# A change to a kernel

A Trainium2 kernel in raw Bass. Each change is traced through the code before it is run; then its result is given, and at the end why.

## The kernel

This version passes the check below. Parts that the changes do not touch are left out, as marked.

~~~python
import math
from contextlib import ExitStack
import concourse.bass as bass
from concourse import mybir
from concourse.alu_op_type import AluOpType as ALU
F32 = mybir.dt.float32
BF16 = mybir.dt.bfloat16
F16 = mybir.dt.float16
ACT = mybir.ActivationFunctionType
X = mybir.AxisListType.X
P = 128
D = 256
C = D // P
# ... lines 14 to 18 left out
PARTS = 3
ROWS = 6 * DK
NE = 8
DE = 128
HID = 1024
HC = HID // P
HALF = HID // 2
ACT_SCALE = 2.0 ** 10
TAP_SCALE = 2.0 ** 13
# ... lines 28 to 47 left out
def lay_out(nc, ctx, net):
    def sb(name, shape, dt=F32):
        return ctx.enter_context(nc.sbuf_tensor(name, shape, dt))
    net.bank = [ctx.enter_context(nc.psum_tensor(f"bank{i}", [P, 512], F32)) for i in range(8)]
    nb = net.nb
    net.x = sb("x_all", [P, nb, D])
    net.moments = sb("moments_all", [P, nb, 2])
    net.var_eps = sb("var_eps_all", [P, nb, 1])
    net.rstd = sb("rstd_all", [P, nb, 1])
    net.minus_half = sb("minus_half", [P, nb, 1])
    net.wT = sb("wT", [P, 8, C, D])
    net.w1T = sb("w1T", [P, C, HID], BF16)
    net.w2T = sb("w2T", [P, HC, D], BF16)
    net.w_dequant = sb("w_dequant", [P, 2])
    net.conv_w = sb("conv_w", [P, C, 3, 2, HID], F16)
    net.conv_bias = sb("conv_bias", [P, HID], BF16)
    net.half_scale = sb("half_scale", [P, 1])
    net.half_scale_127 = sb("half_scale_127", [P, 1])
    net.rel = sb("rel", [P, 2 * P], BF16)
    net.bias_col = sb("bias_col", [P, C, 4])
    net.bias_row = sb("bias_row", [P, 4, D])
    net.prob_bias = sb("prob_bias", [P, 1])
    net.id_f = sb("id_f", [P, P])
    net.id_b = sb("id_b", [P, P], BF16)
    net.ones_b = sb("ones_b", [P, P], BF16)
    net.pick = sb("pick", [PARTS * H, H, P], BF16)
def prepare(nc, net, ins):
    with ExitStack() as ctx:
        def sb(name, shape, dt=F32):
            return ctx.enter_context(nc.sbuf_tensor(name, shape, dt))
        sem = Semaphores(nc, "w")
# ... lines 79 to 83 left out
        w_scale = sb("w_scale", [P, 2])
# ... lines 85 to 117 left out
        nb = net.nb
# ... lines 119 to 283 left out
def project(nc, net, layer, with_context, ins):
# ... lines 285 to 291 left out
    with ExitStack() as ctx:
        def sb(name, shape, dt=F32):
            return ctx.enter_context(nc.sbuf_tensor(f"{tag}_{name}", shape, dt))
        sem = Semaphores(nc, tag)
        normed = sb("normed", [P, 2, 2, D])
        ctx_in = sb("ctx_in", [P, 2, 2, D])
        xT = sb("xT", [P, 2, C, 2 * P])
        cT = sb("cT", [P, 2, C, 2 * P])
        parts = [sb(f"parts{j}", [P, 2, PARTS, C * 2 * P], BF16) for j in range(nj)]
# ... lines 301 to 307 left out
        xT_copied = sem("xT_copied")
# ... lines 309 to 323 left out
        bank_x, bank_c = net.bank[0], net.bank[1]
        bank_j = net.bank[2:2 + nj]
        bank_v = net.bank[5:7]
        with nc.Block() as block:
# ... lines 328 to 366 left out
            def _(v):
                def norm(p, u, first):
                    if not first:
                        v.wait_ge(xT_done, p - 1)
                    for s in range(2):
                        i = nc.vector.tensor_scalar(normed[:, u, s, :], at(net.x, 2 * p + s), at(net.moments[:, :, 0:1], 2 * p + s),
                                                    at(net.rstd, 2 * p + s), ALU.subtract, ALU.mult)
                    i.then_inc(normed_ready, 1)
# ... lines 375 to 477 left out
            def _(pe):
                def turn(p, u, first, loads):
                    pe.wait_ge(normed_ready, p + 1)
                    if not first:
                        pe.wait_ge(xT_copied, p)
                    for c in range(C):
                        for s in range(2):
                            i = nc.tensor.transpose(bank_x[:, (c * 2 + s) * P:(c * 2 + s + 1) * P],
                                                    normed[:, u, s, c * P:(c + 1) * P], net.id_f[:, :])
                    i.then_inc(xT_done, 1)
                    if with_context:
                        if not first:
                            pe.wait_ge(cT_copied, p)
                        pe.wait_ge(ctx_loaded[u], 16 * loads)
                        for c in range(C):
                            for s in range(2):
                                i = nc.tensor.transpose(bank_c[:, (c * 2 + s) * P:(c * 2 + s + 1) * P],
                                                        ctx_in[:, u, s, c * P:(c + 1) * P], net.id_f[:, :])
                        i.then_inc(cT_done, 1)
# ... lines 497 to 542 left out
def ge(engine, semaphore, value):
    if not (isinstance(value, int) and value <= 0):
        engine.wait_ge(semaphore, value)
# ... lines 546 to 548 left out
        engine.nop(nofuse=True)
def attend(nc, net, layer):
    tag = f"a{layer}"
    nb = net.nb
    pos = layer == 1
    m_out = 4 * layer + 3
    with ExitStack() as ctx:
        def sb(name, shape, dt=F32):
            return ctx.enter_context(nc.sbuf_tensor(f"{tag}_{name}", shape, dt))
        sem = Semaphores(nc, tag)
# ... lines 559 to 597 left out
        out_done = sem("out_done")
        x_biased = sem("x_biased")
        x_added = sem("x_added")
# ... lines 601 to 625 left out
        with nc.Block() as block:
# ... lines 627 to 656 left out
            def active(k, u, t):
                static = isinstance(k, int)
                return (not static or k < nb, not static or 1 <= k <= nb, not static or k >= 2)
            @block.tensor
            def _(pe):
# ... lines 662 to 670 left out
                def turn(k, u, q):
                    pe.wait_ge(added, 4 * k + q + 1)
                    ge(pe, max_done, 4 * k + q)
                    for n in range(4):
                        i = nc.tensor.transpose(bank_turn[:, n * P:(n + 1) * P], s_T[:, u % 2, 4 * q + n, :], net.id_f[:, :])
                    i.then_inc(turned, 1)
# ... lines 677 to 728 left out
                def slot(k, u, t):
# ... lines 730 to 798 left out
                pipeline(pe, nb, slot)
            @block.scalar
            def _(act):
                def copy_positions(p, g, f):
# ... lines 803 to 805 left out
                    nc.scalar.activation(pos_T[:, g, f * fill:(f + 1) * fill, :].rearrange("p i n -> p (i n)"), bank_pos[:, :],
                                         ACT.Copy).then_inc(pos_copied, 1)
# ... lines 808 to 819 left out
                def low_waits_before(engine, m, q):
                    if not (isinstance(m, int) and m == 0):
                        low_waits(engine, m - 1, q)
                def slot(k, u, t):
                    do_s, do_e, do_o = active(k, u, t)
# ... lines 825 to 828 left out
                    if do_e:
                        act.wait_ge(rows_done, m + 1)
                        ge(act, shifted, 4 * m - 4)
                        nc.scalar.activation(neg_rows[:, (u - 1) % 2, :], rows_ps, ACT.Copy).then_inc(rows_copied, 1)
# ... lines 833 to 837 left out
                    if do_o:
                        act.wait_ge(attnT_done, n + 1)
                        ge(act, out_done, n)
                        nc.scalar.activation(attnT[:, :, :].rearrange("p c t -> p (c t)"), bank_misc[:, 0:D], ACT.Copy).then_inc(attnT_copied, 1)
# ... lines 842 to 854 left out
                pipeline(act, nb, slot)
            @block.gpsimd
            def _(pool):
                def negative_parts(k, u):
# ... lines 859 to 864 left out
                    nc.gpsimd.tensor_tensor(neg_rest[:, :], neg_max[:, b, :], a, ALU.subtract).then_inc(neg_step, 1)
# ... lines 866 to 868 left out
                    nc.gpsimd.tensor_tensor(c, neg_rest[:, :], bb, ALU.subtract).then_inc(neg_ready, 1)
                def slot(k, u, t):
                    do_s, do_e, do_o = active(k, u, t)
                    if do_o:
                        n = k - 2
                        ge(pool, x_added, n - 1)
                        nc.gpsimd.tensor_tensor(x_bias[:, u % 2, :], at(net.x, n), net.bias_row[:, 2 * layer + 1, :], ALU.add).then_inc(x_biased, 1)
                    for q in range(QUADS):
                        if do_s and q == (3 if pos else 2):
                            negative_parts(k, u)
                        if do_e and LOW[q] == "pool":
                            make_low(nc.gpsimd, pool, k - 1, u, q)
                pipeline(pool, nb, slot)
# ... lines 882 to 885 left out
            def _(v):
                def quad(ap, q):
                    return ap[:, 4 * q:4 * q + 4, :]
                def maximum(k, u, q):
# ... lines 890 to 893 left out
                    nc.vector.tensor_reduce(neg_max[:, u % 2, 4 * q:4 * q + 4], src, X, ALU.max, negate=True).then_inc(max_done, 1)
                def add_positions(k, u, q, pair):
# ... lines 896 to 899 left out
                    nc.vector.tensor_tensor(quad(s_T[:, u % 2, :, :], q), bank_s[q % 2][:, :].rearrange("p (h t) -> p h t", h=4),
                                            pos_T[:, u // 2, :, :].rearrange("p i (h b) -> p b h i", b=2)[:, u % 2, 4 * q:4 * q + 4, :],
                                            ALU.add).then_inc(added, 1)
                def add_shift(m, u, q):
# ... lines 904 to 906 left out
                    nc.vector.tensor_tensor(z, bank_t[q % 2][:, :].rearrange("p (h t) -> p h t", h=4), z, ALU.add).then_inc(z_ready, 1)
                def normalise(n):
                    v.wait_ge(pv_done, n + 1)
                    out = bank_pv[:, 0:H * VW].rearrange("p (h w) -> p h w", w=VW)
                    nc.vector.reciprocal(sums[:, :], out[:, :, DK]).then_inc(recip, 1)
                    v.wait_ge(recip, n + 1)
                    ge(v, attnT_done, n)
                    nc.vector.tensor_tensor(attn[:, :].rearrange("p (h w) -> p h w", w=DK), out[:, :, 0:DK],
                                            sums[:, :].unsqueeze(2).to_broadcast([P, H, DK]), ALU.mult).then_inc(attn_ready, 1)
                def add_output(n, u):
                    v.wait_ge(out_done, n + 1)
                    v.wait_ge(x_biased, n + 1)
                    nc.vector.tensor_tensor(at(net.x, n), bank_misc[:, 0:D], x_bias[:, u % 2, :], ALU.add).then_inc(x_added, 1)
                def statistics(n):
                    apart(v, x_added, n + 1)
# ... lines 922 to 928 left out
                def slot(k, u, t):
                    do_s, do_e, do_o = active(k, u, t)
# ... lines 931 to 981 left out
                pipeline(v, nb, slot)
                v.wait_ge(stats_ready, nb)
                nc.vector.tensor_scalar(net.var_eps[:, :, 0], net.moments[:, :, 1], LN_EPS, None, ALU.add).then_inc(var_ready, 1)
                v.wait_ge(var_ready, 1)
        sem.release()
def experts(nc, net, ins):
    nb = net.nb
    with ExitStack() as ctx:
        def sb(name, shape, dt=F32):
            return ctx.enter_context(nc.sbuf_tensor(f"m_{name}", shape, dt))
        sem = Semaphores(nc, "m")
        NC = NE + C
# ... lines 994 to 1003 stand in the diff
        tap_scale = sb("tap_scale", [P, 2])
        tap_step = sb("tap_step", [P, 3])
        taps_high = sb("taps_high", [P, HID, 3], F16)
        taps_low = sb("taps_low", [P, HID, 3], F16)
        bias_all = sb("bias_all", [P, HID])
        bias_parts = sb("bias_parts", [P, PARTS, HID], BF16)
        acts = sb("acts", [P, NC, P])
        actsT = sb("actsT", [P, NC, P])
        top = sb("top", [P, 8])
        neg_top = sb("neg_top", [P, 1])
        expd = sb("expd", [P, NE])
        exp_sum = sb("exp_sum", [P, 1])
        recip = sb("recip", [P, 1])
        prob = sb("prob", [P, 16])
        best = sb("best", [P, 8])
        left = sb("left", [P, 16])
        coef = sb("coef", [P, 2, NE])
        stats = sb("stats", [P, 6])
        agg = sb("agg", [P, 2])
        loaded = sem("loaded")
        filled = sem("filled")
        normed_ready = sem("normed_ready")
        taps_loaded = sem("taps_loaded")
        tap_scaled = sem("tap_scaled")
# ... lines 1028 to 1033 stand in the diff
        unit_done = sem("unit_done")
        tanh_ready = sem("tanh_ready")
        gated_ready = sem("gated_ready")
# ... lines 1037 to 1043 stand in the diff
        var_ready = sem("var_ready")
        final = sem("final")
        bank_x = net.bank[0]
        logits = bank_x[:, D:D + NE]
        bank_g = [net.bank[1], net.bank[3], net.bank[1]]
        bank_u = [net.bank[2], net.bank[4], net.bank[1]]
# ... lines 1050 to 1063 stand in the diff
                sp.dma_start(router[:, :, :], ins["L0_ffn_router"].rearrange("(c p) e -> p c e", p=P)).then_inc(loaded, 16)
                for c in range(C):
                    s = slice(c * P, (c + 1) * P)
                    sp.dma_start(gate[:, c, :, :], ins["L0_ffn_experts_gate"][:, s, :].rearrange("e p d -> p e d")).then_inc(loaded, 16)
                    sp.dma_start(up[:, c, :, :], ins["L0_ffn_experts_up"][:, s, :].rearrange("e p d -> p e d")).then_inc(loaded, 16)
                    sp.dma_start(shared[:, c, 0, :], ins["L0_ffn_shared_gate"][s, :]).then_inc(loaded, 16)
                    sp.dma_start(shared[:, c, 1, :], ins["L0_ffn_shared_up"][s, :]).then_inc(loaded, 16)
                    sp.dma_start(down[:, NE + c, :], ins["L0_ffn_shared_down"][s, :]).then_inc(loaded, 16)
                sp.dma_start(down[:, 0:NE, :], ins["L0_ffn_experts_down"].rearrange("e p d -> p e d")).then_inc(loaded, 16)
                sp.dma_start(taps[:, :, :].rearrange("p c k -> p (c k)"),
                             ins["L1_ffn_conv_w"].rearrange("c o k -> (c o k)").partition_broadcast(P)).then_inc(taps_loaded, 16)
                sp.dma_start(bias_all[:, :], ins["L1_ffn_conv_b"].partition_broadcast(P)).then_inc(taps_loaded, 16)
                sp.wait_ge(loaded, 192)
                sp.wait_ge(taps_loaded, 32)
            @block.tensor
            def _(pe):
                def turn(k, u):
                    pe.wait_ge(normed_ready, k + 1)
                    ge(pe, exp_ready, k)
                    for c in range(C):
                        i = nc.tensor.transpose(bank_x[:, c * P:(c + 1) * P], normed[:, u, c * P:(c + 1) * P], net.id_f[:, :])
                    i.then_inc(xT_done, 1)
                def route_logits(k, u):
                    pe.wait_ge(xT_copied, k + 1)
# ... lines 1088 to 1133 stand in the diff
            def _(act):
# ... lines 1135 to 1162 stand in the diff
                def subtract(out, in0, in1):
                    nc.gpsimd.tensor_tensor(out, in0, in1, ALU.subtract).then_inc(tap_work, 1)
                pool.wait_ge(tap_scaled, 6)
                flat = taps[:, :, :].rearrange("p c k -> p (c k)")
                high = taps_high[:, :, :].rearrange("p c k -> p (c k)")
                nc.gpsimd.tensor_scalar(flat, flat, tap_scale[:, 0:1], None, ALU.mult).then_inc(tap_work, 1)
                nc.gpsimd.tensor_scalar(bias_all[:, :], bias_all[:, :], tap_scale[:, 1:2], None, ALU.mult).then_inc(tap_work, 1)
                pool.wait_ge(tap_work, 2)
                nc.gpsimd.tensor_copy(high, flat).then_inc(tap_work, 1)
                nc.gpsimd.tensor_copy(bias_parts[:, 0, :], bias_all[:, :]).then_inc(tap_work, 1)
                pool.wait_ge(tap_work, 4)
                subtract(taps_low[:, :, :].rearrange("p c k -> p (c k)"), flat, high)
                subtract(bias_all[:, :], bias_all[:, :], bias_parts[:, 0, :])
# ... lines 1176 to 1178 left out
                subtract(bias_parts[:, 2, :], bias_all[:, :], bias_parts[:, 1, :])
# ... lines 1180 to 1184 left out
                for part, values in enumerate((taps_high, taps_low)):
                    for c in range(C):
                        for tap in range(3):
                            nc.gpsimd.tensor_tensor(net.conv_w[:, c, tap, part, :], net.w1T[:, c, :], values[:, :, tap], ALU.mult).then_inc(tap_work, 1)
# ... lines 1189 to 1193 left out
            def _(v):
                def norm(k, u):
                    ge(v, xT_done, k - 1)
                    nc.vector.tensor_scalar(normed[:, u, :], at(net.x, k), at(net.moments[:, :, 0:1], k), at(net.rstd, k),
                                            ALU.subtract, ALU.mult).then_inc(normed_ready, 1)
                def route_begin(k):
                    v.wait_ge(logits_done, k + 1)
                    nc.vector.tensor_copy(left[:, 8:16], logits).then_inc(route, 1)
                    v.wait_ge(route, 9 * k + 1)
                    nc.vector.tensor_reduce(neg_top[:, :], left[:, 8:16], X, ALU.max, negate=True).then_inc(route, 1)
                def route_end(k, u):
                    v.wait_ge(exp_ready, k + 1)
                    nc.vector.reciprocal(recip[:, :], exp_sum[:, :]).then_inc(route, 1)
                    v.wait_ge(route, 9 * k + 3)
                    nc.vector.tensor_scalar(prob[:, 0:NE], expd[:, :], recip[:, :], None, ALU.mult).then_inc(route, 1)
                    apart(v, route, 9 * k + 4)
                    nc.vector.max(top[:, :], prob[:, 0:NE]).then_inc(route, 1)
                    v.wait_ge(route, 9 * k + 5)
                    nc.vector.tensor_copy(best[:, 0:2], top[:, 0:2]).then_inc(route, 1)
                    apart(v, route, 9 * k + 6)
                    nc.vector.match_replace(left[:, :], best[:, :], prob[:, :], 0.0).then_inc(route, 1)
# ... lines 1215 to 1247 stand in the diff
                    apart(v, ln, 2 * k + 1)
# ... lines 1249 to 1254 stand in the diff
                                            apply_absolute_value=True).then_inc(tap_scaled, 1)
                    v.wait_ge(tap_scaled, 1)
                    nc.vector.tensor_scalar(tap_step[:, 1:2], tap_step[:, 0:1], 1e-6, 1.0 / TAP_SCALE, ALU.max, ALU.mult).then_inc(tap_scaled, 1)
                    v.wait_ge(tap_scaled, 2)
                    nc.vector.reciprocal(tap_scale[:, 0:1], tap_step[:, 1:2]).then_inc(tap_scaled, 1)
                    nc.vector.tensor_scalar(tap_step[:, 2:3], tap_step[:, 1:2], net.w_dequant[:, 0:1], 1.0 / ACT_SCALE, ALU.mult, ALU.mult).then_inc(tap_scaled, 1)
                    v.wait_ge(tap_scaled, 4)
                    nc.vector.reciprocal(tap_scale[:, 1:2], tap_step[:, 2:3]).then_inc(tap_scaled, 1)
                    nc.vector.tensor_scalar(net.half_scale[:, :], tap_step[:, 2:3], 0.5, None, ALU.mult).then_inc(tap_scaled, 1)
                    v.wait_ge(tap_scaled, 6)
                nc.vector.memset(prob[:, :], -5.0).then_inc(filled, 1)
# ... lines 1266 to 1274 stand in the diff
                v.wait_ge(var_ready, 1)
        sem.release()
def bitnet(nc, net, out):
    nb = net.nb
    with ExitStack() as ctx:
        def sb(name, shape, dt=F32):
            return ctx.enter_context(nc.sbuf_tensor(f"f_{name}", shape, dt))
        sem = Semaphores(nc, "f")
        id_h = sb("id_h", [P, P], F16)
        normed = sb("normed", [P, D])
# ... lines 1285 to 1290 left out
        deq_parts = sb("deq_parts", [P, 2, 2, D], F16)
        deqT = sb("deqT", [P, 2, C, 2, P + 2], F16)
        tanh = sb("tanh", [P, 2, HALF])
# ... lines 1294 to 1311 left out
        tanh_ready = sem("tanh_ready")
# ... lines 1313 to 1318 left out
        out_done = sem("out_done")
        result_ready = sem("result_ready")
        stored = [sem(f"stored{i}") for i in range(2)]
        bank_y = (net.bank[0:2], net.bank[2:4])
        bank_t = net.bank[4]
        deqT_ps = bank_t[:, 0:2 * P].bitcast(F16)
        bank_q2 = net.bank[5]
        bank_o = net.bank[6]
        def steps(engine, slot):
            for k in range(4):
                slot(k, k % 2, k // 2)
            with engine.Fori(2, nb // 2 - 1) as t:
                for u in range(2):
                    slot(2 * t + u, u, t)
            for k in range(nb - 2, nb + 1):
                slot(k, k % 2, k // 2)
        def active(k):
            static = isinstance(k, int)
            return not static or k < nb - 1, not static or k < nb, not static or k >= 1
        with nc.Block() as block:
            @block.sync
            def _(sp):
                def slot(k, u, t):
                    if active(k)[2]:
                        n, b = k - 1, 1 - u
                        sp.wait_ge(result_ready, n + 1)
                        sp.dma_start(out[bass.ds(n, 1)].rearrange("n p d -> p (n d)"), result[:, b, :]).then_inc(stored[b], 16)
                steps(sp, slot)
                for b in range(2):
                    sp.wait_ge(stored[b], 16 * (nb // 2))
            @block.gpsimd
            def _(pool):
                def lower(k, u):
                    pool.wait_ge(high_ready, k + 1)
                    ge(pool, deqT_done, k - 1)
                    nc.gpsimd.tensor_tensor(deq_parts[:, u, 1, :], deq[:, :], deq_parts[:, u, 0, :], ALU.subtract).then_inc(low_ready, 1)
                def slot(k, u, t):
                    if active(k)[0]:
                        lower(k + 1, 1 - u)
                lower(0, 0)
                steps(pool, slot)
            @block.tensor
            def _(pe):
                def turn(k, u):
                    pe.wait_ge(low_ready, k + 1)
                    ge(pe, deqT_copied, k)
                    for c in range(C):
                        for part in range(2):
                            i = nc.tensor.transpose(deqT_ps[:, (c * 2 + part) * P:(c * 2 + part + 1) * P],
                                                    deq_parts[:, u, part, c * P:(c + 1) * P], id_h[:, :])
                    i.then_inc(deqT_done, 1)
                def product(k, u, half, first):
                    bank = bank_y[u][half][:, :]
                    ch = slice(half * HALF, (half + 1) * HALF)
                    if first:
                        pe.wait_ge(deqT_copied, k + 1)
                        ge(pe, silu_ready, 2 * k + half - 3)
                        nc.tensor.matmul(bank, net.ones_b[:, :], net.conv_bias[:, ch], start=True, stop=False)
                    terms = [(tap, c, a, w) for tap in range(3) for c in range(C) for a, w in ((0, 0), (0, 1), (1, 0))]
                    for n, (tap, c, a, w) in list(enumerate(terms))[0 if first else 9:9 if first else 18]:
                        i = nc.tensor.matmul(bank, deqT[:, u, c, a, tap:tap + P], net.conv_w[:, c, tap, w, ch],
# ... lines 1380 to 1382 left out
                def slot(k, u, t):
                    before, product_too, end = active(k)
# ... lines 1385 to 1389 left out
                    if end:
# ... lines 1391 to 1397 left out
                    if before:
                        turn(k + 1, 1 - u)
                    if end:
                        pe.wait_ge(q2T_copied, n + 1)
                        ge(pe, result_ready, n)
                        for c in range(HC):
                            i = nc.tensor.matmul(bank_o[:, 0:D], q2T[:, c, :], net.w2T[:, c, :], start=(c == 0), stop=(c == HC - 1))
                        i.then_inc(out_done, 1)
                pe.wait_ge(init, 4)
                turn(0, 0)
                steps(pe, slot)
            @block.scalar
            def _(act):
                def upper(k, u):
                    act.wait_ge(quant1, 8 * k + 8)
                    ge(act, deqT_done, k - 1)
                    nc.scalar.activation(deq_parts[:, u, 0, :], deq[:, :], ACT.Copy).then_inc(high_ready, 1)
                def copy_turned(k, u):
                    act.wait_ge(deqT_done, k + 1)
                    ge(act, conv_done, 2 * k - 2)
                    nc.scalar.activation(deqT[:, u, :, :, 1:P + 1], deqT_ps.rearrange("p (c n t) -> p c n t", c=C, n=2),
                                         ACT.Copy).then_inc(deqT_copied, 1)
                def tangent(k, u, half):
                    act.wait_ge(conv_done, 2 * k + half + 1)
                    ge(act, silu_ready, 2 * k + half - 1)
                    nc.scalar.activation(tanh[:, half, :], bank_y[u][half][:, :], ACT.Tanh, scale=net.half_scale[:, :]).then_inc(tanh_ready, 1)
                def slot(k, u, t):
                    before, product_too, end = active(k)
                    n = k - 1
                    if end:
                        tangent(n, 1 - u, 1)
                        act.wait_ge(quant2, 7 * n + 7)
                        ge(act, q2_ready, n)
                        nc.scalar.activation(round2[:, :], silu2[:, :], ACT.Copy, bias=ROUND, scale=scale2[:, :]).then_inc(rounded, 1)
                    if product_too:
                        tangent(k, u, 0)
                    if before:
                        upper(k + 1, 1 - u)
                    if end:
                        act.wait_ge(q2T_done, n + 1)
                        ge(act, out_done, n)
                        nc.scalar.activation(q2T[:, :, :].rearrange("p c t -> p (c t)"), bank_q2[:, :].bitcast(BF16), ACT.Copy).then_inc(q2T_copied, 1)
                    if before:
                        copy_turned(k + 1, 1 - u)
# ... lines 1442 to 1444 left out
                steps(act, slot)
            @block.vector
            def _(v):
                def quantise(k):
                    nc.vector.tensor_scalar(normed[:, :], at(net.x, k), at(net.moments[:, :, 0:1], k), at(net.rstd, k),
                                            ALU.subtract, ALU.mult).then_inc(quant1, 1)
                    v.wait_ge(quant1, 8 * k + 1)
                    nc.vector.tensor_reduce(big1[:, :], normed[:, :], X, ALU.max, apply_absolute_value=True).then_inc(quant1, 1)
                    v.wait_ge(quant1, 8 * k + 2)
                    nc.vector.tensor_scalar(inv1[:, 0:1], big1[:, :], 1e-5, 1.0 / 127.0, ALU.max, ALU.mult).then_inc(quant1, 1)
                    v.wait_ge(quant1, 8 * k + 3)
                    nc.vector.reciprocal(scale1[:, :], inv1[:, 0:1]).then_inc(quant1, 1)
                    nc.vector.tensor_scalar(inv1[:, 1:2], inv1[:, 0:1], ACT_SCALE, None, ALU.mult).then_inc(quant1, 1)
                def quantise_end(k):
                    v.wait_ge(quant1, 8 * k + 5)
                    nc.vector.tensor_scalar(round1[:, :], normed[:, :], scale1[:, :], ROUND, ALU.mult, ALU.add).then_inc(quant1, 1)
                    v.wait_ge(quant1, 8 * k + 6)
                    nc.vector.tensor_scalar(q1[:, :], round1[:, :], -ROUND, 127.0, ALU.add, ALU.min).then_inc(quant1, 1)
                    v.wait_ge(quant1, 8 * k + 7)
                    ge(v, low_ready, k)
                    nc.vector.tensor_scalar(deq[:, :], q1[:, :], inv1[:, 1:2], None, ALU.mult).then_inc(quant1, 1)
                def silu(k, u, half):
                    s = slice(half * HALF, (half + 1) * HALF)
                    v.wait_ge(tanh_ready, 2 * k + half + 1)
                    ge(v, rounded, k)
                    nc.vector.scalar_tensor_tensor(out=silu2[:, s], in0=tanh[:, half, :], scalar=1.0, in1=bank_y[u][half][:, :],
                                                   op0=ALU.add, op1=ALU.mult).then_inc(silu_ready, 1)
                    v.wait_ge(silu_ready, 2 * k + half + 1)
                    ge(v, quant2, 7 * k)
                    nc.vector.tensor_reduce(big2[:, half:half + 1], silu2[:, s], X, ALU.max, apply_absolute_value=True).then_inc(quant2, 1)
                def slot(k, u, t):
                    before, product_too, end = active(k)
                    n, b = k - 1, 1 - u
                    if end:
# ... lines 1479 to 1482 left out
                        nc.vector.tensor_scalar(step2[:, :], big2_all[:, :], net.half_scale_127[:, :], 1e-5 / 127.0, ALU.mult, ALU.max).then_inc(quant2, 1)
# ... lines 1484 to 1512 left out
    net = Net()
    net.nb = ins["x"].shape[0]
    pairs = net.nb // 2
    net.q_scr = [nc.dram_tensor(f"q_scratch{n}", (pairs, PARTS, P, C * 2 * P), BF16, kind="Internal").ap() for n in range(2)]
    net.k_scr = [nc.dram_tensor(f"k_scratch{n}", (pairs, PARTS, P, C * 2 * P), BF16, kind="Internal").ap() for n in range(2)]
    net.v_scr = [nc.dram_tensor(f"v_scratch{n}", (pairs, P, 2 * H * PARTS * VW), BF16, kind="Internal").ap() for n in range(2)]
# ... lines 1519 to 1542 left out
~~~

## The check

Each version is built for the chip and then run in the instruction-level simulator with its race detector on. The run must end, and the outputs must be finite and agree with the reference within bounds. A version can fail by a data race, a semaphore race, a deadlock, NaN or inf, wrong values, a read of memory that it has not written, or a refusal by the build. The simulator fills memory that was never written with NaN and refuses most reads of bytes that still belong to an earlier tile.

## Change 1, to the kernel above

~~~diff
--- before.py
+++ after.py
@@ -994,10 +994,19 @@
         gate = sb("gate", [P, C, NE, DE])
         up = sb("up", [P, C, NE, DE])
         shared = sb("shared", [P, C, 2, D])
+        gate_parts = sb("gate_parts", [P, C, 2, NE, DE], F16)
+        up_parts = sb("up_parts", [P, C, 2, NE, DE], F16)
+        shared_parts = sb("shared_parts", [P, C, 2, 2, D], F16)
+        largest = sb("largest", [P, 4])
+        largest_row = sb("largest_row", [1, 1])
+        ones_row = sb("ones_row", [1, P])
+        w_scale = sb("w_scale", [P, 1])
+        w_step = sb("w_step", [P, 5])
         down = sb("down", [P, NC, D])
         router = sb("router", [P, C, NE])
         normed = sb("normed", [P, 2, D])
         xT = sb("xT", [P, 2, C, P])
+        x_parts = sb("x_parts", [P, 2, 2, C, P], F16)
         tanh = sb("tanh", [P, 3, 512])
         gated = sb("gated", [P, 3, 512])
         taps = sb("taps", [P, HID, 3])
@@ -1028,6 +1037,13 @@
         tap_work = sem("tap_work")
         xT_done = sem("xT_done")
         xT_copied = sem("xT_copied")
+        x_high = sem("x_high")
+        x_low = sem("x_low")
+        scaling = sem("scaling")
+        largest_turned = sem("largest_turned")
+        largest_spread = sem("largest_spread")
+        w_high = sem("w_high")
+        w_low = sem("w_low")
         logits_done = sem("logits_done")
         route = sem("route")
         exp_ready = sem("exp_ready")
@@ -1037,7 +1053,7 @@
         acts_ready = sem("acts_ready")
         actsT_done = sem("actsT_done")
         actsT_copied = sem("actsT_copied")
-        out_done = sem("out_done")
+        down_done = sem("down_done")
         x_added = sem("x_added")
         ln = sem("ln")
         stats_ready = sem("stats_ready")
@@ -1050,14 +1066,20 @@
         bank_a = net.bank[5:7]
         bank_o = net.bank[7]
         UNITS = ((0, 4), (4, 8), (8, 10))
+        PIECES = [(w[:, c, lo:hi, :], w_parts[:, c, :, lo:hi, :]) for lo, hi in UNITS[:2]
+                  for w, w_parts in ((gate, gate_parts), (up, up_parts)) for c in range(C)]
+        PIECES += [(shared[:, c, :, :], shared_parts[:, c, :, :, :]) for c in range(C)]
         def steps(engine, slot):
-            for u in range(2):
-                slot(u, u)
+            for k in range(2):
+                slot(k, k % 2)
             with engine.Fori(1, nb // 2 - 1) as t:
                 for u in range(2):
                     slot(2 * t + u, u)
-            for u in range(2):
-                slot(nb - 2 + u, u)
+            for k in range(nb - 2, nb + 1):
+                slot(k, k % 2)
+        def active(k):
+            static = isinstance(k, int)
+            return not static or k < nb, not static or k >= 1, not static or k < nb - 1
         with nc.Block() as block:
             @block.sync
             def _(sp):
@@ -1088,46 +1110,58 @@
                     for c in range(C):
                         i = nc.tensor.matmul(logits, xT[:, u, c, :], router[:, c, :], start=(c == 0), stop=(c == C - 1))
                     i.then_inc(logits_done, 1)
+                def unit(k, u, n):
+                    lo, hi = UNITS[n]
+                    ge(pe, acts_ready, (3 * k, 3 * k - 1, 3 * k + 1)[n])
+                    for w, bank in (((gate_parts, bank_g[n]), (up_parts, bank_u[n])) if n < 2 else ((shared_parts, bank_g[n]),)):
+                        terms = [(c, a, b) for c in range(C) for a, b in ((0, 0), (0, 1), (1, 0))]
+                        for m, (c, a, b) in enumerate(terms):
+                            rhs = w[:, c, b, lo:hi, :] if n < 2 else w[:, c, b, :, :]
+                            i = nc.tensor.matmul(bank[:, :], x_parts[:, u, a, c, :], rhs.rearrange("p e d -> p (e d)"),
+                                                 start=(m == 0), stop=(m == len(terms) - 1))
+                    i.then_inc(unit_done, 1)
+                def turn_acts(k, n):
+                    lo, hi = UNITS[n]
+                    pe.wait_ge(acts_ready, 3 * k + n + 1)
+                    ge(pe, actsT_copied, 3 * k + n - (0 if n == 0 else 1))
+                    for e in range(lo, hi):
+                        i = nc.tensor.transpose(bank_a[n % 2][:, (e - lo) * P:(e - lo + 1) * P], acts[:, e, :], net.id_f[:, :])
+                    i.then_inc(actsT_done, 1)
+                def sum_down(k, n):
+                    lo, hi = UNITS[n]
+                    pe.wait_ge(actsT_copied, 3 * k + n + 1)
+                    if n == 0:
+                        ge(pe, x_added, k)
+                    for e in range(lo, hi):
+                        i = nc.tensor.matmul(bank_o[:, 0:D], actsT[:, e, :], down[:, e, :], start=(e == 0), stop=(e == NC - 1))
+                    i.then_inc(down_done, 1)
                 def slot(k, u):
-                    for n, (lo, hi) in enumerate(UNITS):
-                        if n == 2:
-                            pe.wait_ge(acts_ready, 3 * k + 1)
-                            if not (isinstance(k, int) and k == nb - 1):
-                                turn(k + 1, 1 - u)
-                        elif n == 0:
-                            ge(pe, acts_ready, 3 * k)
-                        else:
-                            ge(pe, acts_ready, 3 * k - 1)
-                        for w, bank in (((gate, bank_g[n]), (up, bank_u[n])) if n < 2 else ((shared, bank_g[n]),)):
-                            for c in range(C):
-                                rhs = w[:, c, lo:hi, :] if n < 2 else w[:, c, :, :]
-                                i = nc.tensor.matmul(bank[:, :], xT[:, u, c, :], rhs.rearrange("p e d -> p (e d)"),
-                                                     start=(c == 0), stop=(c == C - 1))
-                        i.then_inc(unit_done, 1)
-                    if not (isinstance(k, int) and k == nb - 1):
-                        route_logits(k + 1, 1 - u)
-                    def turn_acts(n):
-                        lo, hi = UNITS[n]
-                        pe.wait_ge(acts_ready, 3 * k + n + 1)
-                        ge(pe, actsT_copied, 3 * k + n - 1)
-                        for e in range(lo, hi):
-                            i = nc.tensor.transpose(bank_a[n % 2][:, (e - lo) * P:(e - lo + 1) * P], acts[:, e, :], net.id_f[:, :])
-                        i.then_inc(actsT_done, 1)
-                    def sum_down(n):
-                        lo, hi = UNITS[n]
-                        pe.wait_ge(actsT_copied, 3 * k + n + 1)
-                        for e in range(lo, hi):
-                            i = nc.tensor.matmul(bank_o[:, 0:D], actsT[:, e, :], down[:, e, :], start=(e == 0), stop=(e == NC - 1))
-                        return i
-                    turn_acts(0)
-                    turn_acts(1)
-                    ge(pe, x_added, k)
-                    sum_down(0)
-                    turn_acts(2)
-                    sum_down(1)
-                    sum_down(2).then_inc(out_done, 1)
+                    units, end, after = active(k)
+                    if units:
+                        pe.wait_ge(x_low, k + 1)
+                        if isinstance(k, int) and k == 0:
+                            pe.wait_ge(w_low, len(PIECES))
+                        unit(k, u, 0)
+                    if end:
+                        turn_acts(k - 1, 2)
+                        sum_down(k - 1, 1)
+                        sum_down(k - 1, 2)
+                    if units:
+                        unit(k, u, 1)
+                        turn_acts(k, 0)
+                        unit(k, u, 2)
+                        if after:
+                            turn(k + 1, 1 - u)
+                        sum_down(k, 0)
+                        turn_acts(k, 1)
+                        if after:
+                            route_logits(k + 1, 1 - u)
+                pe.wait_ge(scaling, 5)
+                nc.tensor.transpose(bank_o[0:1, 0:P], largest[:, 3:4], net.id_f[:, :]).then_inc(largest_turned, 1)
+                pe.wait_ge(scaling, 6)
+                nc.tensor.matmul(bank_o[:, 0:1], ones_row[:, :], largest_row[:, :], start=True, stop=True).then_inc(largest_spread, 1)
+                turn(0, 0)
                 pe.wait_ge(loaded, 192)
-                turn(0, 0)
                 route_logits(0, 0)
                 steps(pe, slot)
             @block.scalar
@@ -1135,28 +1169,44 @@
                 def copy_x(k, u):
                     act.wait_ge(xT_done, k + 1)
                     ge(act, unit_done, 3 * k - 3)
+                    nc.scalar.activation(x_parts[:, u, 0, :, :].rearrange("p c t -> p (c t)"), bank_x[:, 0:D], ACT.Copy,
+                                         scale=ACT_SCALE).then_inc(x_high, 1)
                     nc.scalar.activation(xT[:, u, :, :].rearrange("p c t -> p (c t)"), bank_x[:, 0:D], ACT.Copy).then_inc(xT_copied, 1)
                 def route_exp(k):
                     act.wait_ge(route, 9 * k + 2)
                     nc.scalar.activation(expd[:, :], logits, ACT.Exp, bias=neg_top[:, :], accum_out=exp_sum[:, :]).then_inc(exp_ready, 1)
+                def tangent(k, n):
+                    act.wait_ge(unit_done, 3 * k + n + 1)
+                    ge(act, gated_ready, 3 * k + n - 2)
+                    w = 512 if n < 2 else D
+                    nc.scalar.activation(tanh[:, n, 0:w], bank_g[n][:, 0:w], ACT.Tanh, scale=w_step[:, 3:4]).then_inc(tanh_ready, 1)
+                def copy_acts(k, n):
+                    lo, hi = UNITS[n]
+                    act.wait_ge(actsT_done, 3 * k + n + 1)
+                    ge(act, down_done, 3 * k + n - 2)
+                    nc.scalar.activation(actsT[:, lo:hi, :].rearrange("p e t -> p (e t)"), bank_a[n % 2][:, 0:(hi - lo) * P],
+                                         ACT.Copy).then_inc(actsT_copied, 1)
                 def slot(k, u):
-                    last = isinstance(k, int) and k == nb - 1
-                    for n in range(3):
-                        act.wait_ge(unit_done, 3 * k + n + 1)
-                        ge(act, gated_ready, 3 * k + n - 2)
-                        w = 512 if n < 2 else D
-                        nc.scalar.activation(tanh[:, n, 0:w], bank_g[n][:, 0:w], ACT.Tanh, scale=0.5).then_inc(tanh_ready, 1)
-                        if n == 1 and not last:
+                    units, end, after = active(k)
+                    if units:
+                        tangent(k, 0)
+                    if end:
+                        copy_acts(k - 1, 2)
+                    if units:
+                        tangent(k, 1)
+                        copy_acts(k, 0)
+                        tangent(k, 2)
+                        if after:
                             copy_x(k + 1, 1 - u)
-                    if not last:
-                        route_exp(k + 1)
-                    for n, (lo, hi) in enumerate(UNITS):
-                        act.wait_ge(actsT_done, 3 * k + n + 1)
-                        ge(act, out_done, k)
-                        nc.scalar.activation(actsT[:, lo:hi, :].rearrange("p e t -> p (e t)"), bank_a[n % 2][:, 0:(hi - lo) * P],
-                                             ACT.Copy).then_inc(actsT_copied, 1)
+                        copy_acts(k, 1)
+                        if after:
+                            route_exp(k + 1)
                 copy_x(0, 0)
+                act.wait_ge(scaling, 8)
+                for w, parts in PIECES:
+                    nc.scalar.activation(parts[:, 0, :, :], w, ACT.Copy, scale=w_scale[:, :]).then_inc(w_high, 1)
                 route_exp(0)
+                act.wait_ge(scaling, 11)
                 steps(act, slot)
             @block.gpsimd
             def _(pool):
@@ -1215,33 +1265,34 @@
                     v.wait_ge(route, 9 * k + 7)
                     nc.vector.tensor_tensor(left[:, 0:NE], prob[:, 0:NE], left[:, 0:NE], ALU.subtract).then_inc(route, 1)
                     v.wait_ge(route, 9 * k + 8)
-                    nc.vector.tensor_scalar(coef[:, u, :], left[:, 0:NE], 0.5, None, ALU.mult).then_inc(route, 1)
-                def slot(k, u):
-                    last = isinstance(k, int) and k == nb - 1
-                    if not last:
-                        norm(k + 1, 1 - u)
-                    v.wait_ge(route, 9 * k + 9)
-                    for n, (lo, hi) in enumerate(UNITS):
-                        w = 512 if n < 2 else D
-                        v.wait_ge(tanh_ready, 3 * k + n + 1)
-                        nc.vector.scalar_tensor_tensor(out=gated[:, n, 0:w], in0=tanh[:, n, 0:w], scalar=1.0, in1=bank_g[n][:, 0:w],
-                                                       op0=ALU.add, op1=ALU.mult).then_inc(gated_ready, 1)
-                        v.wait_ge(gated_ready, 3 * k + n + 1)
-                        ge(v, actsT_done, 3 * k)
-                        if n < 2:
-                            for e in range(lo, hi):
-                                i = nc.vector.scalar_tensor_tensor(
-                                    out=acts[:, e, :], in0=gated[:, n, (e - lo) * DE:(e - lo + 1) * DE], scalar=coef[:, u, e:e + 1],
-                                    in1=bank_u[n][:, (e - lo) * DE:(e - lo + 1) * DE], op0=ALU.mult, op1=ALU.mult)
-                        else:
+                    nc.vector.tensor_scalar(coef[:, u, :], left[:, 0:NE], w_step[:, 4:5], None, ALU.mult).then_inc(route, 1)
+                def lower_x(k, u):
+                    v.wait_ge(x_high, k + 1)
+                    v.wait_ge(xT_copied, k + 1)
+                    nc.vector.scalar_tensor_tensor(out=x_parts[:, u, 1, :, :].rearrange("p c t -> p (c t)"),
+                                                   in0=xT[:, u, :, :].rearrange("p c t -> p (c t)"), scalar=ACT_SCALE,
+                                                   in1=x_parts[:, u, 0, :, :].rearrange("p c t -> p (c t)"),
+                                                   op0=ALU.mult, op1=ALU.subtract).then_inc(x_low, 1)
+                def unit(k, u, n):
+                    lo, hi = UNITS[n]
+                    w = 512 if n < 2 else D
+                    v.wait_ge(tanh_ready, 3 * k + n + 1)
+                    nc.vector.scalar_tensor_tensor(out=gated[:, n, 0:w], in0=tanh[:, n, 0:w], scalar=1.0, in1=bank_g[n][:, 0:w],
+                                                   op0=ALU.add, op1=ALU.mult).then_inc(gated_ready, 1)
+                    v.wait_ge(gated_ready, 3 * k + n + 1)
+                    ge(v, actsT_done, 3 * k + n - 2)
+                    if n < 2:
+                        for e in range(lo, hi):
                             i = nc.vector.scalar_tensor_tensor(
-                                out=acts[:, NE:NC, :].rearrange("p e d -> p (e d)"), in0=gated[:, n, 0:D], scalar=0.5,
-                                in1=bank_u[n][:, D:2 * D], op0=ALU.mult, op1=ALU.mult)
-                        i.then_inc(acts_ready, 1)
-                    if not last:
-                        route_begin(k + 1)
-                        route_end(k + 1, 1 - u)
-                    v.wait_ge(out_done, k + 1)
+                                out=acts[:, e, :], in0=gated[:, n, (e - lo) * DE:(e - lo + 1) * DE], scalar=coef[:, u, e:e + 1],
+                                in1=bank_u[n][:, (e - lo) * DE:(e - lo + 1) * DE], op0=ALU.mult, op1=ALU.mult)
+                    else:
+                        i = nc.vector.scalar_tensor_tensor(
+                            out=acts[:, NE:NC, :].rearrange("p e d -> p (e d)"), in0=gated[:, n, 0:D], scalar=w_step[:, 4:5],
+                            in1=bank_u[n][:, D:2 * D], op0=ALU.mult, op1=ALU.mult)
+                    i.then_inc(acts_ready, 1)
+                def finish(k):
+                    v.wait_ge(down_done, 3 * k + 3)
                     nc.vector.tensor_tensor(at(net.x, k), bank_o[:, 0:D], at(net.x, k), ALU.add).then_inc(x_added, 1)
                     apart(v, x_added, k + 1)
                     nc.vector.bn_stats(stats[:, :], at(net.x, k)).then_inc(ln, 1)
@@ -1249,6 +1300,45 @@
                     nc.vector.bn_aggr(agg[:, :], stats[:, :]).then_inc(ln, 1)
                     apart(v, ln, 2 * k + 2)
                     nc.vector.tensor_copy(at(net.moments, k), agg[:, :]).then_inc(stats_ready, 1)
+                def slot(k, u):
+                    units, end, after = active(k)
+                    if after:
+                        norm(k + 1, 1 - u)
+                    if units:
+                        v.wait_ge(route, 9 * k + 9)
+                        unit(k, u, 0)
+                    if end:
+                        finish(k - 1)
+                    if units:
+                        unit(k, u, 1)
+                        unit(k, u, 2)
+                    if after:
+                        lower_x(k + 1, 1 - u)
+                        route_begin(k + 1)
+                        route_end(k + 1, 1 - u)
+                def scale_weights():
+                    nc.vector.memset(ones_row[:, :], 1.0).then_inc(scaling, 1)
+                    v.wait_ge(loaded, 192)
+                    for n, w in enumerate((gate, up, shared)):
+                        nc.vector.tensor_reduce(largest[:, n:n + 1], w[:, :, :, :].rearrange("p c e d -> p (c e d)"), X, ALU.max,
+                                                apply_absolute_value=True).then_inc(scaling, 1)
+                    v.wait_ge(scaling, 4)
+                    nc.vector.tensor_reduce(largest[:, 3:4], largest[:, 0:3], X, ALU.max).then_inc(scaling, 1)
+                    v.wait_ge(largest_turned, 1)
+                    nc.vector.tensor_reduce(largest_row[:, :], bank_o[0:1, 0:P], X, ALU.max).then_inc(scaling, 1)
+                    v.wait_ge(largest_spread, 1)
+                    nc.vector.tensor_scalar(w_step[:, 0:1], bank_o[:, 0:1], 1e-6, 1.0 / TAP_SCALE, ALU.max, ALU.mult).then_inc(scaling, 1)
+                    v.wait_ge(scaling, 7)
+                    nc.vector.reciprocal(w_scale[:, :], w_step[:, 0:1]).then_inc(scaling, 1)
+                    nc.vector.tensor_scalar(w_step[:, 1:2], w_step[:, 0:1], 1.0 / ACT_SCALE, None, ALU.mult).then_inc(scaling, 1)
+                    v.wait_ge(scaling, 9)
+                    nc.vector.tensor_scalar(w_step[:, 3:4], w_step[:, 1:2], 0.5, None, ALU.mult).then_inc(scaling, 1)
+                    nc.vector.tensor_scalar(w_step[:, 4:5], w_step[:, 1:2], w_step[:, 1:2], 0.5, ALU.mult, ALU.mult).then_inc(scaling, 1)
+                    v.wait_ge(scaling, 11)
+                    for n, (w, parts) in enumerate(PIECES):
+                        v.wait_ge(w_high, n + 1)
+                        nc.vector.scalar_tensor_tensor(out=parts[:, 1, :, :], in0=w, scalar=w_scale[:, :], in1=parts[:, 0, :, :],
+                                                       op0=ALU.mult, op1=ALU.subtract).then_inc(w_low, 1)
                 def scale_taps():
                     v.wait_ge(taps_loaded, 32)
                     nc.vector.tensor_reduce(tap_step[:, 0:1], taps[:, :, :].rearrange("p c k -> p (c k)"), X, ALU.max,
@@ -1266,9 +1356,11 @@
                 nc.vector.memset(best[:, :], -5.0).then_inc(filled, 1)
                 v.wait_ge(filled, 2)
                 norm(0, 0)
-                scale_taps()
+                scale_weights()
+                lower_x(0, 0)
                 route_begin(0)
                 route_end(0, 0)
+                scale_taps()
                 steps(v, slot)
                 v.wait_ge(stats_ready, nb)
                 nc.vector.tensor_scalar(net.var_eps[:, :, 0], net.moments[:, :, 1], LN_EPS, None, ALU.add).then_inc(var_ready, 1)
~~~

### Trace

1. The hunks in order.
- Buffers: F16 `gate_parts`, `up_parts`, `shared_parts`, `x_parts`; F32 `largest`, `largest_row`, `ones_row`, `w_scale`, `w_step`.
- Semaphores: seven new ones; `out_done` becomes `down_done`.
- `PIECES` has 10 entries; `steps` gains slot `nb`; `active` is new.
- TensorE: split-F16 `unit`, reordered slot, a prologue through `bank_o`.
- ScalarE: `copy_x` reads `bank_x` twice; `tangent`, `copy_acts`, ten `w_high` copies.
- VectorE: `lower_x`, `unit`, `finish`, `scale_weights`.
- VectorE prologue reordered; `scale_taps()` moves after `route_end(0, 0)`.

2. Does SBUF hold the new buffers? Bytes per partition.
- `lay_out` without the `nb` terms: `wT` 16384, `w1T` 4096, `w2T` 4096, `conv_w` 24576, `conv_bias` 2048, `rel` 512, `bias_row` 4096, identities and ones 1024, small ones about 60. That is about 56900, plus `pick` at 256·H.
- Old `experts` buffers: `gate` and `up` 16384, `shared` 4096, `down` 10240, `normed` and `xT` 4096, `tanh` and `gated` 12288, `taps` 12288, `taps_high` and `taps_low` 12288, `bias_all` 4096, `bias_parts` 6144, `acts` and `actsT` 10240, small ones about 500. That is about 92700.
- New: 8192 + 8192 + 4096 + 2048 + 512 + about 50 = about 23100.
- The sum is about 172700, plus `pick`, plus about 1044·nb. The Trainium skill, "SBUF — State Buffer", gives about 208 KiB usable, 212992 bytes. The attention code indexes heads as `4 * q` with q up to 3, so `pick` is probably 4096. About 36200 bytes remain, enough for nb up to 34. `nb` and `H` are not printed, so the total cannot be formed.

3. The `scaling` count, all on VectorE: memset 1, three reduces 4, `largest[:, 3:4]` 5, `largest_row` 6, `w_step[:, 0:1]` 7, `w_scale` 8, `w_step[:, 1:2]` 9, the last two 11. TensorE waits for 5 and then 6, ScalarE for 8 and 11. Values 8 and 9 rely on VectorE's strict FIFO queue, one producer. Each same-engine read has a wait (4, 7, 9, 11). `w_step[:, 2]` is never read. The transpose `[128,1]` to `bank_o[0:1, 0:P]` and the K=1 matmul into `bank_o[:, 0:1]` are F32 on partition 0. The second write follows the read of the first through `scaling` 6.

4. Can the prologue deadlock? VectorE runs `norm(0,0)` before `scale_weights`. TensorE runs transpose, matmul, `turn(0,0)`. ScalarE's `copy_x(0,0)` needs `xT_done` 1, which depends on `scaling` 6 and not on ScalarE. Then `w_high` feeds `w_low`, `lower_x(0,0)`, `route_begin(0)`, `route_exp(0)`, `route_end`. GpSimd waits for `tap_scaled` 6, which still arrives. No cycle forms.

5. `bank_x` is bank 0: transposes fill columns 0:256 and `logits` is 256:264. The Trainium skill, "PSUM — Partial Sum Buffer", warns that different columns of one bank still collide.
- `route_logits` waits for `xT_copied` k+1, raised by the second ScalarE read, which follows the `x_high` read in the strict FIFO queue.
- `turn(k+1)` waits for `exp_ready` k+1, which follows `route` 9k+2 and so VectorE's read of `logits`.
- `route_exp` follows `route` 9k+2. All three pairs are ordered.

6. Banks 1 and 2. Unit 0 of k waits for `acts_ready` 3k, which unit 2 of k-1 raises after its last read of bank 1. Unit 1 (banks 3, 4) waits for 3k-1, its own previous readers; for k=0 `ge` skips -1. Unit 2 (bank 1) waits for 3k+1. VectorE reads a bank only after `tanh_ready`, so ScalarE has left it.

7. `bank_a`: n=0 and n=2 use bank 5, n=1 uses bank 6.
- `turn_acts(k,0)` waits for `actsT_copied` 3k, the copy (k-1,2) out of bank 5.
- `turn_acts(k,1)` waits for 3k, which covers copy (k-1,1) at 3k-1.
- `turn_acts(k,2)` waits for 3k+1, copy (k,0).
- `acts` is rewritten after `actsT_done` 3k+n-2, the turn (k-1,n). TensorE's order is (0,0), (0,1), (0,2), (1,0), giving count 3k+n+1.
- `actsT` is rewritten after `down_done` 3k+n-2, the `sum_down(k-1,n)`. ScalarE's copies come in the same order.

8. `bank_o`. The group opens at e=0 in slot k and closes at e=9 in slot k+1; no other matmul touches bank 7 in between. `finish(k)` waits for `down_done` 3k+3 and `sum_down(k+1,0)` waits for `x_added` k+1. For k=0 that wait is skipped: is the prologue's VectorE read of `bank_o` ordered? `pe.wait_ge(w_low, len(PIECES))` follows it on VectorE, and closes it.

9. Slot 1 by hand, for deadlock.
- TensorE: `x_low` 2 came from VectorE slot 0, after `copy_x(1)`, after `turn(1)`. Unit(1,0) needs `acts_ready` 3, raised in VectorE slot 0.
- `turn_acts(0,2)` needs `acts_ready` 3 and `actsT_copied` 1. ScalarE runs `tangent(1,0)` and then `copy_acts(0,2)` (`actsT_done` 3), so both `sum_down` calls finish: `down_done` 3.
- VectorE: `norm(2)`, unit(1,0), `finish(0)`, unit(1,1) needing `tanh_ready` 5 and `actsT_done` 2.
- TensorE `turn_acts(1,0)` needs `acts_ready` 4 and `actsT_copied` 3; unit(1,2) needs 4; `turn(2)` needs `exp_ready` 2 from ScalarE slot 0; `sum_down(1,0)` needs `x_added` 1 and `actsT_copied` 4; `turn_acts(1,1)` needs `acts_ready` 5.
- ScalarE `copy_x(2)` precedes `copy_acts(1,1)`, matching TensorE's order. Every wait has an earlier producer.
- Inside `Fori`, k≥2, so `turn_acts(k-1, 2)` waits for 3k-2≥4 and no value is negative. Slot nb-1 skips `after`; slot nb runs only `end`, bringing `stats_ready` to nb.

10. Reuse of `x_parts` and `xT`. `copy_x(k)` waits for `unit_done` 3k-3, the third unit of k-2, the last reader of slot u. That unit followed `x_low` k-1 and, in matmul program order, `route_logits(k-2)`. `lower_x(k)` has no such wait of its own, but `x_high` k+1 carries it. Unit 0 waits for `x_low` k+1, which covers both parts. `gated`, `coef` and `left` are reused on VectorE with waited instructions between.

11. Values and range. Weights scale to at most 8192. A normalised value over 256 elements is at most about 16, so 16·1024 = 16384 fits F16. With s = `w_step[1]` = step/1024, gate = s·bank. `Tanh` gets 0.5·s. The product (1+tanh)·bank_g·bank_u needs 0.5·s², which is `w_step[:, 4:5]`, applied through `coef` and directly for the shared unit. Raw products stay far inside F32. The `rhs` merges `(e d)` contiguously to 512 columns. `PIECES` covers e 0:8 for both c and both shared halves. The dropped low·low term is about 2^-22 relative.

12. Forecast. No race, cycle or scale error follows from the printed lines. The open item is SBUF space, which depends on the unprinted `nb`. The riskiest new access is the first `sum_down(0,0)` write to `bank_o` after the prologue's read, closed by `pe.wait_ge(w_low, len(PIECES))`. The version should pass.

Verdict before the run: it passes the check (chance of passing: 70 in 100).

### Result

The version passed the check.

## Why change 1 passed

A near version failed with a data race:

~~~text
PsumBankConflict: PSUM bank conflict (core 0): DVE READ(bank0) and the earlier PE WRITE(bank0) both use PSUM bank 0, partitions 0-31, and nothing orders them: the earlier instruction is PE instruction #4779 and engine DVE is only synchronized with PE instructions through #4777.
Prior Instruction I-4564 :  PE Matmult out=[dt.float32@bank0_set+256:[[512, 128], [1, 8]]] in=[dt.float32@m_router_set+8:[[16, 128], [1, 8]], dt.float32@m_xT_set+128:[[512, 128], [1, 128]]] start_tensor_calc=False stop_tensor_calc=True tile_size=(128, 128) tile_position=(0, 0)  update:S[m_logits_done]++1
[cut]
~~~

From that version to this one:

~~~diff
--- before.py
+++ after.py
@@ -1269,5 +1269,7 @@
                 def lower_x(k, u):
                     v.wait_ge(x_high, k + 1)
-                    nc.vector.scalar_tensor_tensor(out=x_parts[:, u, 1, :, :].rearrange("p c t -> p (c t)"), in0=bank_x[:, 0:D], scalar=ACT_SCALE,
+                    v.wait_ge(xT_copied, k + 1)
+                    nc.vector.scalar_tensor_tensor(out=x_parts[:, u, 1, :, :].rearrange("p c t -> p (c t)"),
+                                                   in0=xT[:, u, :, :].rearrange("p c t -> p (c t)"), scalar=ACT_SCALE,
                                                    in1=x_parts[:, u, 0, :, :].rearrange("p c t -> p (c t)"),
                                                    op0=ALU.mult, op1=ALU.subtract).then_inc(x_low, 1)
~~~

The tightest place is PSUM bank 0. `bank_x[:, 0:D]` holds the transposed x, and `logits = bank_x[:, D:D + NE]` lies in columns 256:264 of the same bank. The Trainium skill, "PSUM — Partial Sum Buffer", states the rule: two engines on one bank and quadrant collide even on disjoint columns. The message applies the same rule.

In the near version `lower_x` read `in0=bank_x[:, 0:D]` after waiting only for `x_high`. TensorE's `route_logits` waits only for `xT_copied`, so nothing ordered its matmuls with that VectorE read. The message's I-4564 is the closing logits matmul: output at +256, 8 columns, raising `m_logits_done`. The VectorE reader is cut from the message and is likely `lower_x`. It is likely `lower_x(0, 0)`, since #4777 lies just before #4779 and only the prologue puts `turn` directly before `route_logits`. In the prologue the `w_high` waits in `scale_weights` order that read after ScalarE's second copy out of the bank; in the slots, `lower_x(k + 1, 1 - u)` was unordered with that copy too (inferred from the code, not run).

This version reads the SBUF copy, `in0=xT[:, u, :, :]`, so `lower_x` stays off bank 0. `v.wait_ge(xT_copied, k + 1)` orders the read after ScalarE's write of `xT`. VectorE's remaining read of the bank, in `route_begin`, follows `v.wait_ge(logits_done, k + 1)`. The pass is a simulator result; the chip was not run.

The trace in hindsight. Steps 5 to 10 decided it; their semaphore counts recount correctly. Step 3 is false in one phrase: "are F32 on partition 0". The matmul into `bank_o[:, 0:1]` writes all 128 partitions; only its operands lie on partition 0.

Step 5 listed bank 0's accesses correctly but never noted that `lower_x` stays off the bank. Step 10 checked the reuse of `xT`, not `v.wait_ge(xT_copied, k + 1)`, which guards the new read. Step 12 ranked `bank_o` riskiest; the near version broke in bank 0.

Step 2 rested on the unprinted `nb` and a guessed `H`; the build settles the space doubt. Step 4 passed over left-out GpSimd lines; the run ended.

To carry over. When a change adds a reader of data that arrives in a PSUM bank which also holds another matmul's output, list every engine that touches the bank, whatever the columns, and find a wait between each pair. Where the reader takes the SBUF copy instead, check that a wait orders it after that copy, as `v.wait_ge(xT_copied, k + 1)` does here.
